# A change to a kernel

A Trainium2 kernel in raw Bass. Each change is traced through the code before it is run; then its result is given, and at the end why.

## The inputs

From the reference program:

~~~python
kernel_name = 'mk_gnn_ffn_d1_gnn_r8_9b7e7c'
~~~

The reference program's inputs, by name, type and shape:

~~~text
x: float32 [1250, 768]
src: int32 [21250]
dst: int32 [21250]
L0_gnn_W1: float32 [1024, 768]
L0_gnn_att_src1: float32 [8, 128]
L0_gnn_att_dst1: float32 [8, 128]
L0_gnn_b1: float32 [1024]
L0_gnn_W2: float32 [768, 1024]
L0_gnn_att_src2: float32 [1, 768]
L0_gnn_att_dst2: float32 [1, 768]
L0_gnn_b2: float32 [768]
L0_ffn_fc1_w: float32 [384, 768]
L0_ffn_fc1_b: float32 [384]
L0_ffn_fc2_w: float32 [768, 384]
L0_ffn_fc2_b: float32 [768]
L0_ffn_gate_pair: float32 [6, 2, 768]
L0_ffn_atom_in_w: float32 [5, 384, 768]
L0_ffn_atom_in_b: float32 [5, 384]
L0_ffn_atom_out_w: float32 [5, 768, 384]
L0_ffn_atom_out_b: float32 [5, 768]
L0_ffn_balance_bias: float32 [6, 2]
~~~

## The kernel

This version passes the check below. Parts that the changes do not touch are left out, as marked.

~~~python
from contextlib import ExitStack
import concourse.bass as bass
from concourse import mybir
F32 = mybir.dt.float32
F32R = mybir.dt.float32r
F16 = mybir.dt.float16
I32 = mybir.dt.int32
ACT = mybir.ActivationFunctionType
ALU = mybir.AluOpType
RMAX = bass.bass_isa.ReduceOp.max
N, D = 1250, 768
H, C = 8, 128
HC = H * C
FH = 384
NE = 21250
NP = 125
NT = N // NP
NG = NT // 2
GW = 2 * NP
# ... lines 20 to 32 stand in the diff
NCLS, NATOM = 6, 5
TOK = 32
QW = D // 4
UNIT0, PIECE = 256, 128
# ... lines 37 to 45 left out
PIECES = [0, 834, 1667, 2500]
# ... lines 47 to 49 left out
FUSED = NT - 2
# ... lines 51 to 53 left out
WH = HC + 2 * H
THIRDS = ((6, 0, 352), (7, 352, 704), (5, 704, WH))
HALVES = ((6, 0, 512), (7, 512, HC))
LAST_HALVES = ((4, 0, 512), (7, 512, HC))
LOGIT0 = HC - 704
# ... lines 59 to 71 left out
def ds(start, size):
    return bass.ds(start, size)
# ... lines 74 to 109 left out
def gnn_ffn_kernel(nc, x, src_cols, dst_cols, dst_rows, W1, W1T, as1T, ad1T, b1c, W2, W2T, as2T, ad2T,
                   b2, fc1T, fc1b, fc2T, fc2b, gate_pair, atom_inT, atom_inb, atom_outT, atom_outb,
                   balance, out):
    h1_d = nc.dram_tensor("h1_scratch", (N, HC), F32).ap()
    row_d = nc.dram_tensor("src_logit_rows", (H, 2, N), F32).ap()
    lc_d = nc.dram_tensor("log_count_scratch", (N, N), F32).ap()
    rden_d = nc.dram_tensor("reciprocal_scratch", (NT, H, NP), F32).ap()
    ctx = ExitStack()
    with ctx:
        def sb(name, shape, dt=F32, where=ctx):
            return where.enter_context(nc.sbuf_tensor(name, shape, dt))
        def sem(name):
            return ctx.enter_context(nc.semaphore(name))
        ident = sb("ident", [128, 128])
        zeros16 = sb("zeros16", [NP, 128], F16)
# ... lines 125 to 129 left out
        nad1 = sb("nad1", [NP, H, NT])
        nad2 = sb("nad2", [NP, NT])
        b1_sb = sb("b1_sb", [C, H])
        fc1b_sb = sb("fc1b_sb", [128, KF])
# ... lines 134 to 140 stand in the diff
        w_ctx = ExitStack()
        w2n_sb = sb("w2n_sb", [128, KD, HC], F32, w_ctx)
        w_ctx.close()
        w_ctx = ExitStack()
        atom_w = [sb(f"atom_w{i}", [128, KD * FH], F32, w_ctx) for i in range(2)]
        tok_ctx = ExitStack()
        gp = sb("gp", [NCLS, 2, D], F32, tok_ctx)
        tok_ctx.close()
        tok_ctx = ExitStack()
        bo = sb("bo", [NCLS, 2, D], F32, tok_ctx)
        tok_ctx.close()
        tok_ctx = ExitStack()
        cw = sb("cw", [NCLS, 2, D], F32, tok_ctx)
        tok_ctx.close()
        w_ctx.close()
        w_ctx = ExitStack()
        w2_sb = sb("w2_sb", [128, KC, D + 2], F32, w_ctx)
        w_ctx.close()
        w2_lo = sb("w2_lo", [128, KC, D + 2], F32R)
        two_ctx = ExitStack()
        h2_hi = sb("h2_hi", [NP, NT, D], F32R, two_ctx)
        x5 = sb("x5", [NP, D], F32, two_ctx)
        lo_ctx = ExitStack()
        h1Tt_lo = [sb(f"h1Tt_lo{p}", [C, H, NP], F32R, lo_ctx) for p in range(2)]
        rdT = [sb(f"rdT{p}", [C, H, NP], F32, lo_ctx) for p in range(2)]
        lo_ctx.close()
        atom_w.append(sb("atom_w2", [128, KD * FH], F32, two_ctx))
        whole = ExitStack()
        gT = sb("gT", [128, KF, GW], F32, whole)
        whole.close()
        gT_lo = sb("gT_lo", [128, KF, GW], F32R, two_ctx)
        tok_x = sb("tok_x", [NCLS, D], F32, two_ctx)
# ... lines 173 to 179 stand in the diff
        srcf = sb("srcf", [CE, NCH], F32, early)
        dstf = sb("dstf", [CE, NCH], F32, early)
        qa = sb("qa", [CE, NCH], F32, early)
        qb = sb("qb", [CE, NCH], F32, early)
        qc = sb("qc", [CE, NCH], F32, early)
        dsr = sb("dsr", [NS, 2 * CE], I32, early)
        cmin = sb("cmin", [NS, 2], F32, early)
        cmax = sb("cmax", [NS, 2], F32, early)
        tlo = sb("tlo", [NS, NW], F32, early)
        cidx = sb("cidx", [NS, 2, 2], F32, early)
        a2 = sb("a2", [NS, 2, NW], F32, early)
# ... lines 191 to 225 stand in the diff
        whole = ExitStack()
        w1_sb = sb("w1_sb", [128, KD, WH], F32, whole)
        whole.close()
        w1_lo = sb("w1_lo", [128, KD, WH], F32R, p1)
        xn[1] = sb("xn1", [NP, D], F32, p1)
        xT_hi = [sb(f"xT_hi{p}", [128, KD, NP], F32R, p1) for p in range(2)]
        whole = ExitStack()
# ... lines 233 to 240 stand in the diff
        cols = [sb(f"cols{p}", [NP, 2 * H], F32, p1) for p in range(2)]
        p1.close()
        p3 = ExitStack()
        asb = [sb("asb0", [128, 2, N], F32, p3), None]
        L = [sb(f"L{r}", [NP, N], F32, p3) for r in range(RING)]
        PT_lo = [sb(f"PT_lo{p}", [NP, GW], F32R, p3) for p in range(2)]
# ... lines 247 to 255 left out
        once = ExitStack()
        rdA = [sb(f"rdA{p}", [C, H, NP], F32, once) for p in range(2)]
        once.close()
        asb[1] = sb("asb1", [128, 2, N], F32, p3)
        h1p_hi = [sb(f"h1p_hi{q}", [NP, 2, C], F32R, p3) for q in range(2)]
        h1p_lo = [sb(f"h1p_lo{q}", [NP, 2, C], F32R, p3) for q in range(2)]
        PT_hi = [sb(f"PT_hi{p}", [NP, 2, GW], F32R, p3) for p in range(2)]
        PT_diff = [sb(f"PT_diff{p}", [NP, GW], F32R, p3) for p in range(2)]
        pad3 = sb("pad3", [128, 476], F32, p3)
        PT = [sb(f"PT{s}", [NP, NT, GW], F32, p3) for s in range(2)]
        once = ExitStack()
        sb("pad_hT", [C, (H - 1) * N], F32, once)
        wrow2 = sb("wrow2", [2, HC], F32, once)
        once.close()
        hT = sb("hT", [C, H, N], F32, p3)
        p3.close()
        p4 = ExitStack()
        w2_ctx = ExitStack()
        w2_hi = sb("w2_hi", [128, KC, D + 2], F32R, w2_ctx)
        w2_ctx.close()
        x2 = [sb(f"x2_{j}", [NP, D], F32, p4) for j in range(2)]
        fc1_sb = sb("fc1_sb", [128, KD, FH], F32, p4)
        whole = ExitStack()
        fc2_sb = sb("fc2_sb", [128, KF, D], F32, whole)
        whole.close()
# ... lines 281 to 314 left out
        PT5_hi = sb("PT5_hi", [NP, NT, GW], F32R, p4)
        PT5_lo = sb("PT5_lo", [NP, NT, GW], F32R, p4)
# ... lines 317 to 319 left out
        gT_hi = sb("gT_hi", [128, KF, GW], F32R, p4)
        p4.close()
        bank = [ctx.enter_context(nc.psum_tensor(f"bank{b}", [128, 512], F32)) for b in range(8)]
# ... lines 323 to 333 left out
        logit_full, logit_rows, column_full, logit_done, h1_full, h1_out = (
            sem(n) for n in ("logit_full", "logit_rows", "column_full", "logit_done", "h1_full", "h1_out"))
        h1_stored = [sem(f"h1_stored{p}") for p in range(2)]
        rows_stored = sem("rows_stored")
# ... lines 338 to 346 stand in the diff
        nmr_ready, asb_first = sem("nmr_ready"), sem("asb_first")
        as1c_out, row1_full, row1_out = sem("as1c_out"), sem("row1_full"), sem("row1_out")
        head_first = sem("head_first")
# ... lines 350 to 384 left out
        def _(sp):
# ... lines 386 to 388 left out
            def store_lc(t):
                sp.wait_ge(lc_done, t + 1)
                flat = lc_d.rearrange("n m -> (n m)")[t * NP * N:(t + 1) * NP * N]
                for a, b in ROWS:
                    sp.dma_start(flat.rearrange("(w p r) -> p w r", w=SUB, p=NP)[a:b, :, :],
                                 LCw[t % 2][a:b, :].rearrange("p (w r) -> p w r", w=SUB)).then_inc(lc_stored[t % 2], 16)
# ... lines 395 to 430 left out
            def load_logits(q, h, b):
                c0, c1 = PIECES[b:b + 2]
                row = row_d[ds(h, 1), :, :].rearrange("a b n -> a (b n)")[:, c0:c1]
                sp.dma_start(asb[q][:, :, :].rearrange("p b n -> p (b n)")[:, c0:c1],
                             row.to_broadcast([128, c1 - c0])).then_inc(asb_in[q], 16)
# ... lines 436 to 531 left out
            sp.dma_start(b2_sb[:, :], b2.to_broadcast([128, D])).then_inc(bias_in, 16)
            sp.dma_start(fc2b_sb[:, :], fc2b.to_broadcast([128, D])).then_inc(bias_in, 16)
# ... lines 534 to 567 left out
            for a, b in ROWS:
                sp.dma_start(out[N - GW + a:N - GW + b, :], x2f[0][a:b, :]).then_inc(out_stored[0], 16)
            sp.wait_ge(out_done[1], NG)
            for a, b in ROWS:
                sp.dma_start(out[N - NP + a:N - NP + b, 0:HALF], x2f[1][a:b, 0:HALF]).then_inc(out_stored[1], 16)
            sp.wait_ge(out_done[1], NG + 1)
            sp.dma_start(out[N - NP:N - NP + CUT, HALF:D], x2f[1][0:CUT, HALF:D]).then_inc(out_stored[1], 16)
# ... lines 575 to 578 left out
        def _(pool):
            pool.memset(ident[:, :], 0.0).then_inc(consts_made, 1)
            pool.wait_ge(consts_made, 1)
            pool.affine_select(out=ident[:, :], in_=ident[:, :], compare_op=ALU.not_equal, fill=1.0,
# ... lines 583 to 595 stand in the diff
                          allow_small_or_imprecise_dtypes=True).then_inc(consts_made, 1)
            pool.memset(powers[:, 0:1], -0.5).then_inc(powers_set, 1)
            pool.memset(powers[:, 1:4], 0.5).then_inc(powers_set, 1)
            def scale_by_sums(t):
                p = t % 2
                pool.wait_ge(sq_ready, t)
                pool.tensor_scalar(var[p][:, :], mv[p][:, 1:2], 1.0 / D, LN_EPS, ALU.mult, ALU.add).then_inc(rstd_ready, 1)
                pool.wait_ge(rstd_ready, 2 * t)
                pool.tensor_tensor(rstd[:, t:t + 1], var[p][:, :], powers[:, 0:1], ALU.pow).then_inc(rstd_ready, 1)
                if t not in CENTRED:
                    pool.wait_ge(rstd_ready, 2 * t + 1)
                    pool.wait_ge(xn_ready, 1)
                    pool.tensor_scalar(nmr[p][:, :], stats[p][:, 0, 0:1], rstd[:, t:t + 1], None, ALU.mult
# ... lines 609 to 619 left out
            pool.dma_start(row_d[:, :, ROWN:N], rows1[:, :, ROWN:N]).then_inc(rows_stored, 16)
# ... lines 621 to 623 left out
            def add_bias(n):
                pool.wait_ge(x5_in, TWO * (n + 1))
                pool.tensor_tensor(x5[:, :], x5[:, :], b2_sb[0:NP, :], ALU.add).then_inc(xb_done, 1)
            def start_out(n):
# ... lines 628 to 630 left out
                pool.tensor_tensor(x2f[j][:, :], x2[j][:, :], fc2b_sb[0:NP, :], ALU.add).then_inc(x2f_done[j], 1)
# ... lines 632 to 675 left out
        def _(act):
# ... lines 677 to 681 left out
            for k in range(0, KD, 2):
                act.dma_start(w1_sb[:, k:k + 2, 0:HC], W1T.rearrange("(k p) n -> p k n", p=128)[:, k:k + 2, :]
# ... lines 684 to 691 left out
            def first_turned():
                act.wait_ge(xt_full, 1)
                act.copy(xT_first[:, 0:4, :], bank[3][:, 0:4 * NP].rearrange("p (k n) -> p k n", k=4))
                act.copy(xT_first[:, 4:6, :], bank[4][:, 0:2 * NP].rearrange("p (k n) -> p k n", k=2)
# ... lines 696 to 704 left out
                act.copy(xT_hi[p][:, 4:6, :], bank[4][:, 0:2 * NP].rearrange("p (k n) -> p k n", k=2)
                         ).then_inc(xT_ready, 1)
            def log_counts(t):
# ... lines 708 to 714 stand in the diff
            def features_out(t):
                act.wait_ge(h1_full, t + 1)
                freed(act, h1_stored[t % 2], TWO * (t // 2))
                pieces = THIRDS if t < FUSED else LAST_HALVES if t == NT - 1 else HALVES
# ... lines 719 to 725 left out
                for b, c0, c1 in pieces:
                    c1 = min(c1, HC)
                    c = act.activation(h1st[t % 2][:, c0:c1], bank[b][0:NP, 0:c1 - c0], ACT.Copy, scale=scale)
                    if c0 != pieces[-1][1]:
# ... lines 730 to 760 left out
            def store_h1(t):
                act.wait_ge(h1_out, t + 1)
                for a, b in ROWS:
                    act.dma_start(h1_d[t * NP + a:t * NP + b, :], h1st[t % 2][a:b, :]).then_inc(h1_stored[t % 2], 16)
# ... lines 765 to 770 left out
            for k in range(KD):
                act.wait_ge(w1_in[k // 2], 16)
                act.copy(w1_hi[:, k, 0:HC], w1_sb[:, k, 0:HC]).then_inc(w1_hi_done, 1)
# ... lines 774 to 819 left out
            def evac(hh, k, first=False, last=False):
# ... lines 821 to 824 left out
                for b in range(5):
# ... lines 826 to 829 left out
                    if b == PART // 2 and not (first and k - lag < NG):
# ... lines 831 to 833 left out
                        act.copy(PT[(k - lag) % 2][:, PART + 1, :], turned[0:NP, GW:2 * GW]).then_inc(tb_evac, 1)
                    else:
                        act.copy(PT[(k - lag) % 2][:, 2 * b:2 * b + 2, :],
                                 turned[0:NP, 0:2 * GW].rearrange("p (s n) -> p s n", s=2)).then_inc(tb_evac, 1)
# ... lines 838 to 851 left out
            def sums_out(hh, k, first=False, last=False):
# ... lines 853 to 861 left out
                act.copy(hT[:, ds(h, 1), g * GW:(g + 1) * GW].rearrange("c h n -> c (h n)"),
                         bank[2 + (k - lag) % 2][:, 0:GW]).then_inc(agg_out, 1)
# ... lines 864 to 897 left out
            def tile_of_hT(p, i):
# ... lines 899 to 901 left out
                act.copy(h1Tt_hi[p][:, :, :], hT[:, :, ds((2 * i + p) * NP, NP)]).then_inc(tile_ready, 1)
# ... lines 903 to 938 left out
            def evac_5(i, first=False):
                for b in range(5):
# ... lines 941 to 943 left out
                    act.copy(PT5_hi[:, 2 * b:2 * b + 2, :],
                             bank[T5BANK[i][b]][0:NP, 0:2 * GW].rearrange("p (s n) -> p s n", s=2)).then_inc(tb_evac, 1)
# ... lines 946 to 984 left out
            def units_out(part):
                for c in range(0, len(UNITS[part]), 4):
                    rows, at0 = TOK * min(4, len(UNITS[part]) - c), c // 4 * PIECE
                    last = act.copy(pre[0:rows, at0:at0 + PIECE], bank[7][0:rows, UNIT0 + at0:UNIT0 + at0 + PIECE])
                last.then_inc(pre_done, 1)
# ... lines 990 to 1039 left out
            act.dma_start(out[N - NP + CUT:N, HALF:D], x2f[1][CUT:NP, HALF:D]).then_inc(out_stored[1], 16)
        @block.tensor
        def _(pe):
            def keep_busy(count):
                for _ in range(count):
                    pe.transpose(bank[3][:, 0:128], ident[:, :], ident[:, :])
            def spans_turned():
# ... lines 1047 to 1068 stand in the diff
                for b in range(3):
                    pe.matmul(bank[b][0:NP, 0:CLOSE], zeros16[:, 0:NP],
# ... lines 1071 to 1086 stand in the diff
            def turn(t):
                pe.wait_ge(xn_ready, t + 1)
                freed(pe, xT_ready, t)
                freed(pe, rows_out, t - 2)
                for k in range(KD):
                    b, c = (3, k) if k < 4 else (4, k - 4)
                    mm = pe.transpose(bank[b][:, c * NP:(c + 1) * NP], xn[t % 2][:, k * 128:(k + 1) * 128],
                                      ident[0:NP, 0:NP])
# ... lines 1095 to 1104 left out
            def logit_columns(t):
                pe.wait_ge(logit_rows, NT - FUSED)
                alone(pe)
                c0 = COLUMN0 + 2 * H * (t - FUSED)
                pe.transpose(bank[5][0:NP, c0:c0 + 2 * H], tile_rows[t % 2][:, :], ident[0:2 * H, 0:2 * H]
                             ).then_inc(column_full, 1)
            def logit_turn(t):
# ... lines 1112 to 1116 left out
                pe.transpose(bank[4][0:H, TURNED:TURNED + NP], cols[t % 2][:, 0:H], ident[0:NP, 0:NP]
                             ).then_inc(rows_full, 1)
            def spread_last(j):
                pe.wait_ge(as1c_out, j + 1)
                pe.wait_ge(xT_ready, NT)
                if j == 0:
                    pe.wait_ge(h1_out, FUSED)
                    pe.transpose(bank[3][0:NP, NP:2 * NP], cols[ROWT % 2][:, 0:1].to_broadcast([NP, NP]), ident[0:NP, 0:NP])
# ... lines 1125 to 1128 left out
            def products(t, parts=(0, 1, 2), pieces=None, count=None):
                whole = pieces in (None, THIRDS[2:])
# ... lines 1131 to 1169 left out
            def first_products():
                pe.wait_ge(xT_ready, 1)
                for k in range(KD):
                    pe.wait_ge(w1_in[k // 2], 16)
                    for b, c0, c1 in THIRDS:
                        c1 = min(c1, HC)
# ... lines 1176 to 1253 left out
            def turn_reciprocals(hh, k, first=False, last=False):
# ... lines 1255 to 1263 left out
                pe.transpose(bank[4][0:t1 - t0, 0:NP], rden[q][:, t0:t1], ident[0:NP, 0:NP]).then_inc(rden_turned, 1)
# ... lines 1265 to 1534 left out
            def ffn_down_last():
                terms = ((gT_hi, fc2_hi, gelu_done, 2 * (NG - 1) + 1), (gT_hi, fc2_lo, None, 0),
                         (gT_lo, fc2_hi, gelu_lower, NG))
                for ms in ((0, 1), (2,)):
                    for b in range(2):
                        for part, (rows, weights, made, before) in enumerate(terms):
                            for m in ms:
                                if made is not None and b == 0:
                                    pe.wait_ge(made, before + m + 1)
# ... lines 1544 to 1589 left out
        def _(dve):
            def first_statistics():
# ... lines 1592 to 1595 left out
                dve.wait_ge(stat_step, 1)
                alone(dve)
                dve.bn_aggr(mv[0][:, :], stats[0][:, :, :]).then_inc(stat_step, 1)
# ... lines 1599 to 1605 stand in the diff
            dve.tensor_reduce(cmax[:, :], chunks, mybir.AxisListType.X, ALU.max).then_inc(span_step, 1)
            dve.wait_ge(span_step, 2)
            dve.wait_ge(consts_made, 7)
            for j in range(2):
                s = dve.tensor_scalar(a2[:, j, :], tlo[:, :], float(WD - 1), cmin[:, j:j + 1], ALU.add, ALU.is_ge)
            s.then_inc(span_step, 1)
            dve.wait_ge(span_step, 3)
            for j in range(2):
                s = dve.scalar_tensor_tensor(a3[:, j, :], tlo[:, :], cmax[:, j:j + 1], a2[:, j, :], ALU.is_le, ALU.mult)
            s.then_inc(span_step, 1)
            dve.wait_ge(span_step, 4)
            for e in range(2):
                s = dve.tensor_scalar(v0[:, e, :], a3[:, 0, :], cidx[:, e, 0:1], None, ALU.mult)
            s.then_inc(span_step, 1)
            dve.wait_ge(span_step, 5)
            for e in range(2):
                s = dve.scalar_tensor_tensor(vv[:, e * NW:(e + 1) * NW], a3[:, 1, :], cidx[:, e, 1:2], v0[:, e, :],
                                             ALU.mult, ALU.max)
# ... lines 1624 to 1651 stand in the diff
                ins.then_inc(plan_step, 1)
                dve.wait_ge(plan_step, planned[0])
            then(dve.tensor_scalar(flat(nf), first, 1.0, -1.0, ALU.max, ALU.mult))
            then(dve.tensor_reduce(st[:, :], nf[:, :, :], mybir.AxisListType.X, ALU.min))
            then(dve.tensor_tensor(off[0][:, :, :], nf[:, :, :], wide(st), ALU.subtract))
            then(dve.tensor_scalar(flat(off[1]), flat(off[0]), 15.0, None, ALU.min))
            then(dve.tensor_tensor(sw[:, :, :], off[1][:, :, :], wide(st), ALU.add))
            then(dve.tensor_tensor(flat(need[0]), last, flat(sw), ALU.subtract))
# ... lines 1660 to 1701 stand in the diff
            def mend(t):
                dve.wait_ge(ln_done, t + 1)
                v = LCw[t % 2][:, :]
                dve.scalar_tensor_tensor(v, v, 1e30, v, ALU.mult, ALU.min).then_inc(lc_done, 1)
            def first_column_out():
                dve.wait_ge(first_logits, 1)
                dve.wait_ge(rstd_ready, 1)
                dve.tensor_scalar(cols[0][:, 0:H], bank[5][0:NP, LOGIT0:LOGIT0 + H], rstd[:, 0:1], None, ALU.mult)
                dve.tensor_scalar(nad1[:, :, 0], bank[5][0:NP, LOGIT0 + H:LOGIT0 + 2 * H], rstd[:, 0:1], SLOPE - 1.0,
                                  ALU.mult, ALU.mult).then_inc(col_done, 1)
            def column_scaled(t):
                dve.wait_ge(h1_out, t + 1)
                dve.tensor_scalar(nad1[:, :, t], cols[t % 2][:, H:2 * H], SLOPE - 1.0, None, ALU.mult).then_inc(col_done, 1)
            def rows_of(t):
# ... lines 1716 to 1718 left out
                dve.tensor_scalar(rows1[:, 1, t * NP:(t + 1) * NP], turned, SLOPE, None, ALU.mult).then_inc(rows_out, 1)
# ... lines 1720 to 1724 left out
            def last_rows():
                dve.wait_ge(logit_rows, NT - FUSED)
                for t in range(FUSED, NT):
                    source = tile_rows[t - FUSED][0:H, :]
                    dve.tensor_copy(rows1[:, 0, t * NP:(t + 1) * NP], source)
                    dve.tensor_scalar(rows1[:, 1, t * NP:(t + 1) * NP], source, SLOPE, None, ALU.mult
# ... lines 1731 to 1736 left out
            def logit_columns_out(t):
                j = t - FUSED
                c0 = COLUMN0 + 2 * H * j
                dve.wait_ge(column_full, NT - FUSED)
                dve.tensor_copy(as1c[:, j:j + 1], bank[5][0:NP, c0:c0 + 1]).then_inc(as1c_out, 1)
                dve.tensor_scalar(nad1[:, :, t], bank[5][0:NP, c0 + H:c0 + 2 * H], SLOPE - 1.0, None, ALU.mult
                                  ).then_inc(logit_done, 1)
            def row_last(j):
                dve.wait_ge(row1_full, j + 1)
                spread_tiles = ((ROWT, NP), (FUSED, 0)) if j == 0 else ((NT - 1, 0),)
                for t, c0 in spread_tiles:
                    dve.tensor_copy(asb[0][0:NP, 0, t * NP:(t + 1) * NP], bank[3 + j][0:NP, c0:c0 + NP])
                    r = dve.tensor_scalar(asb[0][0:NP, 1, t * NP:(t + 1) * NP], bank[3 + j][0:NP, c0:c0 + NP], SLOPE, None,
                                          ALU.mult)
# ... lines 1751 to 1755 left out
                    r = dve.tensor_copy(wrow2[:, c * 256:(c + 1) * 256], bank[4][32 * c:32 * c + 2, 0:256])
                r.then_inc(watt_done, 1)
            def watt2_out():
                dve.wait_ge(wattp, 4)
# ... lines 1760 to 1766 stand in the diff
            ahead = one_hots(0, *plan_of(0))
            dve.wait_ge(attz_set, 1)
            dve.wait_ge(att1_in, 16 * 2)
            spread = attz[:, :, :].rearrange("c h m -> c (h m)")
# ... lines 1771 to 1774 left out
            for k in range(KD):
# ... lines 1776 to 1780 left out
                dve.tensor_tensor(w1_lo[:, k, 0:HC], w1_sb[:, k, 0:HC], w1_hi[:, k, 0:HC].bitcast(F32),
# ... lines 1782 to 1790 left out
            dve.tensor_copy(w1_hi[:, :, HC:WH], turned).then_inc(watt_done, 1)
            dve.wait_ge(watt_done, 2)
            dve.tensor_tensor(w1_lo[:, :, HC:WH], turned, w1_hi[:, :, HC:WH].bitcast(F32), ALU.subtract
# ... lines 1794 to 1837 left out
            def reciprocals(hh, k, first=False, last=False):
# ... lines 1839 to 1843 left out
                dve.tensor_scalar(dn[q][:, t0:t1], den[q][:, t0:t1], EPS, None, ALU.add).then_inc(dn_done, 1)
                dve.wait_ge(dn_done, m + 1)
                dve.reciprocal(rden[q][:, t0:t1], dn[q][:, t0:t1]).then_inc(rden_ready, 1)
            def logits(hh, k, first=False, last=False):
                if last:
                    return
                for tiles in blocks(k, first):
                    for s in tiles:
# ... lines 1852 to 1861 left out
                        dve.scalar_tensor_tensor(L[s % RING][:, :], asb[q][0:NP, 1, :],
                                                 nad1[:, ds(h, 1), t:t + 1].rearrange("p h t -> p (h t)"),
                                                 asb[q][0:NP, 0, :], ALU.add, ALU.max).then_inc(stt_done, 1)
# ... lines 1865 to 1909 left out
            def scale(p, i):
# ... lines 1911 to 1917 left out
                dve.tensor_tensor(part, part, by[p][:, :, :], ALU.mult).then_inc(scaled, 1)
# ... lines 1919 to 1933 left out
            def h2_out(p, i):
                t = 2 * i + p
                dve.wait_ge(h2a_done, t + 1)
                last = bank[2 * p + 1]
# ... lines 1938 to 1944 left out
            def row_of(source, count, start, width):
                dve.wait_ge(row_full, count)
                dve.tensor_copy(as2[:, ds(start, width)], source[0:NP, 0:width]).then_inc(row_out, 1)
# ... lines 1948 to 1979 left out
            def reciprocals_5(i):
                dve.wait_ge(exp_done, NG * H + 2 * i + 2)
                dve.tensor_scalar(dn5[:, :], den5[:, :], EPS, None, ALU.add).then_inc(dn_done, 1)
                dve.wait_ge(dn_done, BATCHES + i + 1)
                dve.reciprocal(rden5[:, :], dn5[:, :]).then_inc(rden_ready, 1)
            def mask_5(n):
# ... lines 1986 to 1995 left out
                dve.tensor_scalar(nm5[:, j:j + 1], mx5[:, j:j + 1], FLOOR, -1.0, ALU.max, ALU.mult).then_inc(nm_ready, 1)
            def norm_5(i, j, first=False):
# ... lines 1998 to 2016 left out
                dve.tensor_scalar(var5[j][:, :], mv5[j][:, 1:2], LN_EPS, None, ALU.add).then_inc(ln_step, 1)
# ... lines 2018 to 2020 left out
                dve.tensor_scalar(y5[j][:, :], x2[j][:, :], mv5[j][:, 0:1], rstd5[j][:, 0:1],
                                  ALU.subtract, ALU.mult).then_inc(y_ready, 1)
# ... lines 2023 to 2158 left out
def kernel(**inputs):
# ... lines 2160 to 2192 left out
    for name, value in fed.items():
        value = np.ascontiguousarray(value)
        arrays[f"in_{name}"] = value
        args.append(nc.dram_tensor(f"in_{name}", value.shape, mybir.dt.from_np(value.dtype), kind="ExternalInput").ap())
# ... lines 2197 to 2200 left out
~~~

## The check

Each version is built for the chip and then run in the instruction-level simulator with its race detector on. The run must end, and the outputs must be finite and agree with the reference within bounds. A version can fail by a data race, a semaphore race, a deadlock, NaN or inf, wrong values, a read of memory that it has not written, or a refusal by the build. The simulator fills memory that was never written with NaN and refuses most reads of bytes that still belong to an earlier tile.

## Change 1, to the kernel above

~~~diff
--- before.py
+++ after.py
@@ -20,13 +20,15 @@
 CE = 125
 NCH = NE // CE
 NS = NCH // 2
-SUB = 5
+SUB = 10
+HW = SUB // 2
 NW = NT * SUB
-WD = N // NW
-TRIP = 3
+WD = 13
+TRIP = 2
 VISIT = 2 * TRIP - 1
 NTRIP = (NCH + VISIT - 1) // VISIT
-COLS = 2 * NCH + 4
+SPAN = NCH + 2
+PAIRS = 2 * SPAN
 CLOSE = 16
 KD, KC, KF = D // 128, HC // 128, FH // 128
 HALF = D // 2
@@ -134,7 +136,7 @@
         tiny = sb("tiny", [NP, 1])
         powers = sb("powers", [NP, 4])
         as1c = sb("as1c", [NP, 2])
-        plan = sb("plan", [1, 2 * NT], I32)
+        plan = sb("plan", [1, 4 * NT], I32)
         w_ctx = ExitStack()
         w1n_sb = sb("w1n_sb", [C, H, D], F32, w_ctx)
         w_ctx.close()
@@ -173,7 +175,7 @@
         tokT = sb("tokT", [128, KD, TOK], F32, two_ctx)
         two_ctx.close()
         early = ExitStack()
-        pad0 = sb("pad0", [NP, 6 * N], F32, early)
+        pad0 = sb("pad0", [NP, 5 * N + 512], F32, early)
         wrow1 = sb("wrow1", [2 * H, D], F32, early)
         srci = sb("srci", [CE, NCH], I32, early)
         dsti = sb("dsti", [CE, NCH], I32, early)
@@ -191,35 +193,35 @@
         a3 = sb("a3", [NS, 2, NW], F32, early)
         v0 = sb("v0", [NS, 2, NW], F32, early)
         vv = sb("vv", [NS, 2 * NW], F32, early)
-        vm = sb("vm", [2 * NW, 1], F32, early)
-        sixteens = sb("sixteens", [1, SUB], F32, early)
-        nf = sb("nf", [1, NT, SUB], F32, early)
-        st = sb("st", [1, NT], F32, early)
-        off = [sb(f"off{i}", [1, NT, SUB], F32, early) for i in range(2)]
-        sw = sb("sw", [1, NT, SUB], F32, early)
-        need = [sb(f"need{i}", [1, NT, SUB], F32, early) for i in range(4)]
-        offw = sb("offw", [1, NT, SUB], F32, early)
+        vm = sb("vm", [NW, 2], F32, early)
+        sixteens = sb("sixteens", [1, HW], F32, early)
+        nf = sb("nf", [1, 2 * NT, HW], F32, early)
+        st = sb("st", [1, 2 * NT], F32, early)
+        off = [sb(f"off{i}", [1, 2 * NT, HW], F32, early) for i in range(2)]
+        sw = sb("sw", [1, 2 * NT, HW], F32, early)
+        need = [sb(f"need{i}", [1, 2 * NT, HW], F32, early) for i in range(4)]
+        offw = sb("offw", [1, 2 * NT, HW], F32, early)
         trip = sb("trip", [1, NT], F32, early)
-        trip2 = sb("trip2", [1, NT], F32, early)
+        trip2 = sb("trip2", [1, NT, 2], F32, early)
         run = [sb(f"run{i}", [1, 20], F32, early) for i in range(5)]
-        packed = sb("packed", [1, 2 * NT], F32, early)
+        packed = sb("packed", [1, 4 * NT], F32, early)
+        rcol = sb("rcol", [CE, 2, SPAN], F32, early)
+        gcol = sb("gcol", [CE, 2, SPAN], F32, early)
         early.close()
         LC = sb("LC", [NP, NT, N])
         p1 = ExitStack()
         iota2 = sb("iota2", [CE, SUB * NP, 2], F16, p1)
-        gcol = sb("gcol", [CE, COLS], F32, p1)
-        r16 = sb("r16", [CE, COLS], F16, p1)
-        g16 = [sb(f"g16_{p}", [CE, COLS], F16, p1) for p in range(2)]
-        hotk = [sb(f"hotk{w}", [CE, TRIP, NP, 2], F16, p1) for w in range(SUB)]
-        hotr = [sb(f"hotr{w}", [CE, TRIP, GW, 2], F16, p1) for w in range(SUB)]
-        LCw = [sb("LCw0", [NP, SUB * GW], F32, p1)]
+        pad_hot = sb("pad_hot", [CE, 160], F32, p1)
+        rg16 = [None, sb("rg16_1", [CE, 2, PAIRS, 2], F16, p1)]
+        hot = [sb(f"hot{w}", [CE, 2, TRIP, NP, 2], F16, p1) for w in range(SUB)]
+        LCw = [sb("LCw0", [NP, N], F32, p1)]
         xin = [sb("xin0", [NP, D], F32, p1)]
         stats = [sb(f"stats{p}", [NP, 2, 6], F32, p1) for p in range(2)]
         mv = [sb(f"mv{p}", [NP, 2], F32, p1) for p in range(2)]
         var = [sb(f"var{p}", [NP, 1], F32, p1) for p in range(2)]
         rstd = sb("rstd", [NP, NT], F32, p1)
         nmr = [sb(f"nmr{p}", [NP, 1], F32, p1) for p in range(2)]
-        LCw.append(sb("LCw1", [NP, SUB * GW], F32, p1))
+        LCw.append(sb("LCw1", [NP, N], F32, p1))
         xin.append(sb("xin1", [NP, D], F32, p1))
         xn = [sb("xn0", [NP, D], F32, p1), None]
         w1_hi = sb("w1_hi", [128, KD, WH], F32R, p1)
@@ -233,8 +235,13 @@
         xT = [sb(f"xT{p}", [128, KD, NP], F32, whole) for p in range(2)]
         whole.close()
         xT_lo = [sb(f"xT_lo{p}", [128, KD, NP], F32R, p1) for p in range(2)]
-        xT_first = sb("xT_first", [128, KD, NP], F32, p1)
-        h1st = [sb(f"h1st{p}", [NP, HC], F32, p1) for p in range(2)]
+        rg16[0] = sb("rg16_0", [CE, 2, PAIRS, 2], F16, p1)
+        pad_rg = sb("pad_rg", [CE, 56], F32, p1)
+        h1st = [sb("h1st0", [NP, HC], F32, p1)]
+        whole = ExitStack()
+        xT_first = sb("xT_first", [128, KD, NP], F32, whole)
+        whole.close()
+        h1st.append(sb("h1st1", [NP, HC], F32, p1))
         rows1 = sb("rows1", [H, 2, N], F32, p1)
         early_exp = sb("early_exp", [NP, 1], F32, p1)
         tile_rows = [sb(f"tile_rows{p}", [2 * H, NP], F32, p1) for p in range(2)]
@@ -338,9 +345,9 @@
         col_done, rows_full, rows_out = sem("col_done"), sem("rows_full"), sem("rows_out")
         span_step, span_turned, edge_step, plan_ready = (
             sem(n) for n in ("span_step", "span_turned", "edge_step", "plan_ready"))
-        plan_step, g16_set = sem("plan_step"), sem("g16_set")
-        hot_ready = [sem(f"hot_ready{w}") for w in range(SUB)]
-        hot_used = [sem(f"hot_used{w}") for w in range(SUB)]
+        plan_step, g16_set, pads_set = sem("plan_step"), sem("g16_set"), sem("pads_set")
+        hot_ready = [sem(f"hot_ready{v}") for v in range(HW)]
+        hot_used = [sem(f"hot_used{v}") for v in range(HW)]
         cnt_full, ln_done, lc_done = (sem(n) for n in ("cnt_full", "ln_done", "lc_done"))
         lc_in = [sem(f"lc_in{g}") for g in range(NG)]
         lc_stored = [sem(f"lc_stored{p}") for p in range(2)]
@@ -583,13 +590,14 @@
                                base=0, pattern=[[-1, 128]], channel_multiplier=1).then_inc(consts_made, 1)
             pool.memset(zeros16[:, :], 0.0).then_inc(consts_made, 1)
             pool.memset(tiny[:, :], 2.0 ** -60).then_inc(consts_made, 1)
-            pool.iota(tlo[:, :], pattern=[[WD, NW]], base=0, channel_multiplier=0,
+            pool.iota(tlo[:, :].rearrange("p (v e) -> p v e", e=2), pattern=[[2 * WD - 1, NW // 2], [WD - 1, 2]],
+                      base=0, channel_multiplier=0,
                       allow_small_or_imprecise_dtypes=True).then_inc(consts_made, 1)
             pool.iota(cidx[:, 0, :], pattern=[[-1, 2]], base=NCH, channel_multiplier=-2,
                       allow_small_or_imprecise_dtypes=True).then_inc(consts_made, 1)
             pool.iota(cidx[:, 1, :], pattern=[[1, 2]], base=1, channel_multiplier=2,
                       allow_small_or_imprecise_dtypes=True).then_inc(consts_made, 1)
-            for w in range(SUB):
+            for w in range(HW):
                 pool.memset(sixteens[:, w:w + 1], float(16 ** w)).then_inc(consts_made, 1)
             for j in range(2):
                 pool.iota(iota2[:, :, j], pattern=[[1, SUB * NP]], base=0, channel_multiplier=0,
@@ -708,7 +716,7 @@
                 act.wait_ge(cnt_full, t + 1)
                 freed(act, lc_stored[t % 2], TWO * (t // 2))
                 for b in range(3):
-                    c0, c1 = b * 2 * GW, min((b + 1) * 2 * GW, SUB * GW)
+                    c0, c1 = b * 2 * GW, min((b + 1) * 2 * GW, N)
                     last = act.activation(LCw[t % 2][:, c0:c1], bank[b][0:NP, 0:c1 - c0], ACT.Ln,
                                           bias=tiny[:, 0:1], scale=2.0)
                 last.then_inc(ln_done, 1)
@@ -1047,22 +1055,21 @@
                 pe.wait_ge(consts_made, 2)
                 keep_busy(26)
                 pe.wait_ge(span_step, 6)
-                pe.transpose(bank[2][0:2 * NW, 0:NS], vv[:, :], ident[0:NS, 0:NS]).then_inc(span_turned, 1)
+                for e in range(2):
+                    mm = pe.transpose(bank[2][0:NW, e * 128:e * 128 + NS], vv[:, e * NW:(e + 1) * NW], ident[0:NS, 0:NS])
+                mm.then_inc(span_turned, 1)
                 keep_busy(8)
                 pe.wait_ge(span_step, 7)
-                pe.transpose(bank[2][0:1, 128:128 + 2 * NW], vm[:, :], ident[0:2 * NW, 0:2 * NW]
-                             ).then_inc(span_turned, 1)
-            def end_of(hot, odd):
-                return hot[:, ds(2 * odd, 1), :, ds(odd, 1)].rearrange("p q n j -> p (q n j)")
+                for e in range(2):
+                    mm = pe.transpose(bank[2][0:1, (2 + e) * 128:(2 + e) * 128 + NW], vm[:, e:e + 1], ident[0:NW, 0:NW])
+                mm.then_inc(span_turned, 1)
             def count_plan(t):
-                aways = pe.value_load(plan[0:1, t:t + 1], min_val=0, max_val=(1 << 4 * SUB) - 1)
-                trips = pe.value_load(plan[0:1, NT + t:NT + t + 1], min_val=1, max_val=(NCH << 15) - 1)
-                start = (trips >> 15).with_bounds(min_val=0, max_val=NCH - 1)
+                trips = pe.value_load(plan[0:1, 2 * (NT + t):2 * (NT + t) + 1], min_val=1, max_val=(NCH << 16) - 1)
                 count = (trips & 63).with_bounds(min_val=1, max_val=NTRIP)
-                before = ((trips >> 6) & 511).with_bounds(min_val=0, max_val=NT * NTRIP)
-                return aways, start, count, before
+                before = ((trips >> 6) & 1023).with_bounds(min_val=0, max_val=NT * NTRIP)
+                return count, before
             def count_edges(t, plan_of_t):
-                aways, start, count, before = plan_of_t
+                count, before = plan_of_t
                 freed(pe, ln_done, t)
                 if t == NT - 1:
                     pe.wait_ge(ln_done, NT - 1)
@@ -1071,16 +1078,14 @@
                               iota2[:, :, :].rearrange("p r j -> p (r j)")[:, 0:CLOSE],
                               start=True, stop=False, skip_group_check=True)
                 with pe.Fori(0, count) as c:
-                    for w in range(SUB):
-                        out = bank[w // 2][0:NP, (w % 2) * GW:(w % 2 + 1) * GW]
-                        odd = ((start + (aways >> (4 * w)) + c) & 1).with_bounds(min_val=0, max_val=1)
-                        pe.wait_ge(hot_ready[w], before + c + 1)
-                        for q, j in ((0, 1), (1, 0), (1, 1), (2, 0)):
-                            pe.matmul(out, hotk[w][:, q, :, j], hotr[w][:, q, :, j], start=False, stop=True,
-                                      skip_group_check=True)
-                        mm = pe.matmul(out, end_of(hotk[w], odd), end_of(hotr[w], odd), start=False, stop=True,
-                                       skip_group_check=True)
-                        mm.then_inc(hot_used[w], 1)
+                    for v in range(HW):
+                        pe.wait_ge(hot_ready[v], before + c + 1)
+                        for w in (2 * v, 2 * v + 1):
+                            out = bank[w // 4][0:NP, (w % 4) * NP:(w % 4 + 1) * NP]
+                            for q, j in ((0, 0), (0, 1), (1, 0)):
+                                mm = pe.matmul(out, hot[w][:, 1, q, :, j], hot[w][:, 0, q, :, j], start=False, stop=True,
+                                               skip_group_check=True)
+                        mm.then_inc(hot_used[v], 1)
                 pe.matmul(bank[0][0:NP, 0:CLOSE], zeros16[:, 0:NP],
                           iota2[:, :, :].rearrange("p r j -> p (r j)")[:, 0:CLOSE],
                           start=False, stop=True, skip_group_check=True).then_inc(cnt_full, 1)
@@ -1599,7 +1604,18 @@
                 dve.wait_ge(stat_step, 2)
                 dve.tensor_scalar(nmr[0][:, :], mv[0][:, 0:1], -1.0, None, ALU.mult).then_inc(stat_step, 1)
                 dve.tensor_scalar(var[0][:, :], mv[0][:, 1:2], LN_EPS, None, ALU.add).then_inc(stat_step, 1)
+            def two_copies(v):
+                flat = v[:, :, :].rearrange("p c s -> p (c s)")
+                return flat[:, 1:1 + 2 * (SPAN - 1)].rearrange("p (c s) -> p c s", c=2)[:, :, 0:NCH]
+            def twice(v):
+                return v[:, :].unsqueeze(1).to_broadcast([CE, 2, NCH])
+            def pairs_of(p, kind):
+                return rg16[p][:, kind, :, :].rearrange("p (c i) j -> p c i j", c=2)[:, :, 0:SPAN // 2, :]
             dve.memset(attz[:, :, :], 0.0).then_inc(attz_set, 1)
+            dve.memset(gcol[:, :, :], -1.0).then_inc(pads_set, 1)
+            dve.memset(rcol[:, :, :], 0.0).then_inc(pads_set, 1)
+            for p in range(2):
+                dve.memset(rg16[p][:, :, :, :], -1.0).then_inc(pads_set, 1)
             dve.wait_ge(edges_in, 3 * TWO)
             chunks = dsr[:, :].rearrange("s (j e) -> s j e", j=2)
             dve.tensor_reduce(cmin[:, :], chunks, mybir.AxisListType.X, ALU.min).then_inc(span_step, 1)
@@ -1624,28 +1640,31 @@
             s.then_inc(span_step, 1)
             first_statistics()
             dve.wait_ge(span_turned, 1)
-            dve.tensor_reduce(vm[:, :], bank[2][0:2 * NW, 0:NS], mybir.AxisListType.X, ALU.max).then_inc(span_step, 1)
+            dve.tensor_reduce(vm[:, :], bank[2][0:NW, 0:2 * 128].rearrange("p (e s) -> p e s", e=2)[:, :, 0:NS],
+                              mybir.AxisListType.X, ALU.max).then_inc(span_step, 1)
             dve.tensor_copy(srcf[:, :], srci[:, :])
             dve.tensor_copy(dstf[:, :], dsti[:, :]).then_inc(edge_step, 1)
             dve.wait_ge(edge_step, 1)
-            dve.tensor_scalar(qa[:, :], srcf[:, :], 1.0 / GW, 0.5 / GW - 0.5, ALU.mult, ALU.add).then_inc(edge_step, 1)
+            dve.tensor_scalar(qa[:, :], srcf[:, :], 1.0 / NP, 0.5 / NP - 0.5, ALU.mult, ALU.add).then_inc(edge_step, 1)
             dve.wait_ge(edge_step, 2)
             dve.tensor_scalar(qb[:, :], qa[:, :], 1.5 * 2.0 ** 23, None, ALU.add).then_inc(edge_step, 1)
             dve.wait_ge(edge_step, 3)
             dve.tensor_scalar(qc[:, :], qb[:, :], -1.5 * 2.0 ** 23, None, ALU.add).then_inc(edge_step, 1)
-            dve.memset(gcol[:, NCH:COLS], -1.0)
-            dve.memset(r16[:, NCH:COLS], 0.0)
             for i in range(5):
                 dve.memset(run[i][:, :], 0.0).then_inc(hot_used[i], 1)
             dve.wait_ge(edge_step, 4)
-            dve.scalar_tensor_tensor(r16[:, 0:NCH], qc[:, :], -float(GW), srcf[:, :], ALU.mult, ALU.add
+            dve.wait_ge(pads_set, 4)
+            dve.scalar_tensor_tensor(two_copies(rcol), twice(qc), -float(NP), twice(srcf), ALU.mult, ALU.add
                                      ).then_inc(edge_step, 1)
-            dve.scalar_tensor_tensor(gcol[:, 0:NCH], dstf[:, :], float(SUB), qc[:, :], ALU.mult, ALU.add
+            dve.scalar_tensor_tensor(two_copies(gcol), twice(dstf), float(SUB), twice(qc), ALU.mult, ALU.add
                                      ).then_inc(edge_step, 1)
+            dve.wait_ge(edge_step, 5)
+            for p in range(2):
+                dve.tensor_copy(pairs_of(p, 0), rcol[:, :, :].rearrange("p c (i j) -> p c i j", j=2)).then_inc(edge_step, 1)
             dve.wait_ge(span_turned, 2)
-            first, last = bank[2][0:1, 128:128 + NW], bank[2][0:1, 128 + NW:128 + 2 * NW]
+            first, last = bank[2][0:1, 256:256 + NW], bank[2][0:1, 384:384 + NW]
             flat = lambda v: v[:, :, :].rearrange("a t w -> a (t w)")
-            wide = lambda v: v[:, :].unsqueeze(2).to_broadcast([1, NT, SUB])
+            wide = lambda v: v[:, :].unsqueeze(2).to_broadcast([1, 2 * NT, HW])
             planned = [0]
             def then(ins):
                 planned[0] += 1
@@ -1660,42 +1679,48 @@
             then(dve.tensor_scalar(flat(need[1]), flat(need[0]), 1.0 / VISIT, (VISIT // 2 - NCH) / VISIT, ALU.mult, ALU.add))
             then(dve.tensor_scalar(flat(need[2]), flat(need[1]), 1.5 * 2.0 ** 23, None, ALU.add))
             then(dve.tensor_scalar(flat(need[3]), flat(need[2]), -1.5 * 2.0 ** 23, 1.0, ALU.add, ALU.max))
-            then(dve.tensor_reduce(run[0][:, 9:19], need[3][:, :, :], mybir.AxisListType.X, ALU.max))
+            then(dve.tensor_reduce(run[0][:, 9:19], flat(need[3]).rearrange("a (t w) -> a t w", t=NT), mybir.AxisListType.X, ALU.max))
             for i, shift in enumerate((1, 2, 4, 8)):
                 then(dve.tensor_tensor(run[i + 1][:, 8:18], run[i][:, 8:18], run[i][:, 8 - shift:18 - shift], ALU.add))
             then(dve.scalar_tensor_tensor(trip[:, :], run[4][:, 8:18], 64.0, run[0][:, 9:19], ALU.mult, ALU.add))
-            then(dve.scalar_tensor_tensor(trip2[:, :], st[:, :], 2.0 ** 15, trip[:, :], ALU.mult, ALU.add))
+            then(dve.scalar_tensor_tensor(trip2[:, :, :], st[:, :].rearrange("a (t e) -> a t e", e=2), 2.0 ** 16,
+                                          trip[:, :].unsqueeze(2).to_broadcast([1, NT, 2]), ALU.mult, ALU.add))
             dve.wait_ge(consts_made, 12)
             then(dve.tensor_tensor(offw[:, :, :], off[1][:, :, :],
-                                   sixteens[:, :].unsqueeze(1).to_broadcast([1, NT, SUB]), ALU.mult))
-            dve.tensor_scalar(packed[:, NT:2 * NT], trip2[:, :], NCH * 2.0 ** 15, None, ALU.add)
-            then(dve.tensor_reduce(packed[:, 0:NT], offw[:, :, :], mybir.AxisListType.X, ALU.add))
+                                   sixteens[:, :].unsqueeze(1).to_broadcast([1, 2 * NT, HW]), ALU.mult))
+            dve.tensor_scalar(packed[:, 2 * NT:4 * NT], flat(trip2), NCH * 2.0 ** 16, None, ALU.add)
+            then(dve.tensor_reduce(packed[:, 0:2 * NT], offw[:, :, :], mybir.AxisListType.X, ALU.add))
             dve.tensor_copy(plan[:, :], packed[:, :]).then_inc(plan_ready, 1)
             def local_rows(t):
-                dve.tensor_scalar(g16[t % 2][:, :], gcol[:, :], -float(t * SUB * NP), None, ALU.add).then_inc(g16_set, 1)
+                dve.tensor_scalar(pairs_of(t % 2, 1), gcol[:, :, :].rearrange("p c (i j) -> p c i j", j=2), -float(t * N), None,
+                                  ALU.add).then_inc(g16_set, 1)
             def plan_of(t):
-                aways = dve.value_load(plan[0:1, t:t + 1], min_val=0, max_val=(1 << 4 * SUB) - 1)
-                trips = dve.value_load(plan[0:1, NT + t:NT + t + 1], min_val=1, max_val=(NCH << 15) - 1)
+                aways = [dve.value_load(plan[0:1, 2 * t + e:2 * t + e + 1], min_val=0, max_val=(1 << 4 * HW) - 1)
+                         for e in range(2)]
+                trips = [dve.value_load(plan[0:1, 2 * (NT + t) + e:2 * (NT + t) + e + 1], min_val=1, max_val=(NCH << 16) - 1)
+                         for e in range(2)]
                 return aways, trips
             def one_hots(t, aways, trips):
-                start = (trips >> 15).with_bounds(min_val=0, max_val=NCH - 1)
-                count = (trips & 63).with_bounds(min_val=1, max_val=NTRIP)
-                before = ((trips >> 6) & 511).with_bounds(min_val=0, max_val=NT * NTRIP)
+                count = (trips[0] & 63).with_bounds(min_val=1, max_val=NTRIP)
+                before = ((trips[0] >> 6) & 1023).with_bounds(min_val=0, max_val=NT * NTRIP)
                 dve.wait_ge(g16_set, t + 1)
                 with dve.Fori(0, count) as c:
-                    for w in range(SUB):
-                        away = ((aways >> (4 * w)) & 15).with_bounds(min_val=0, max_val=15)
-                        pair = ((start + away + VISIT * c) >> 1).with_bounds(min_val=0, max_val=COLS // 2 - TRIP)
-                        dve.wait_ge(hot_used[w], before + c + 1)
-                        dve.tensor_tensor(hotr[w][:, :, :, :],
-                                          iota2[:, 0:GW, :].unsqueeze(1).to_broadcast([CE, TRIP, GW, 2]),
-                                          r16[:, ds(2 * pair, 2 * TRIP)].rearrange("p (q j) -> p q j", j=2)
-                                          .unsqueeze(2).to_broadcast([CE, TRIP, GW, 2]), ALU.is_equal)
-                        dve.tensor_tensor(hotk[w][:, :, :, :],
-                                          iota2[:, w * NP:(w + 1) * NP, :].unsqueeze(1).to_broadcast([CE, TRIP, NP, 2]),
-                                          g16[t % 2][:, ds(2 * pair, 2 * TRIP)].rearrange("p (q j) -> p q j", j=2)
-                                          .unsqueeze(2).to_broadcast([CE, TRIP, NP, 2]), ALU.is_equal
-                                          ).then_inc(hot_ready[w], 1)
+                    for v in range(HW):
+                        dve.wait_ge(hot_used[v], before + c + 1)
+                        for w in (2 * v, 2 * v + 1):
+                            start, away = trips[w // HW] >> 16, (aways[w // HW] >> (4 * (w % HW))) & 15
+                            after = start + away + VISIT * c + 1
+                            pair = ((after >> 1) + (after & 1) * SPAN).with_bounds(min_val=0, max_val=PAIRS - TRIP)
+                            dve.tensor_tensor(hot[w][:, 0, :, :, :],
+                                              iota2[:, 0:NP, :].unsqueeze(1).to_broadcast([CE, TRIP, NP, 2]),
+                                              rg16[t % 2][:, 0, ds(pair, TRIP), :].unsqueeze(2)
+                                              .to_broadcast([CE, TRIP, NP, 2]), ALU.is_equal)
+                            made = dve.tensor_tensor(hot[w][:, 1, :, :, :],
+                                                     iota2[:, w * NP:(w + 1) * NP, :].unsqueeze(1)
+                                                     .to_broadcast([CE, TRIP, NP, 2]),
+                                                     rg16[t % 2][:, 1, ds(pair, TRIP), :].unsqueeze(2)
+                                                     .to_broadcast([CE, TRIP, NP, 2]), ALU.is_equal)
+                        made.then_inc(hot_ready[v], 1)
                 if t + 1 < NT:
                     local_rows(t + 1)
                     return plan_of(t + 1)
@@ -1760,7 +1785,7 @@
                 both = bank[4][:, 0:2 * KC].rearrange("p (k c) -> p k c", k=KC)
                 dve.tensor_copy(watt2[:, :, :], both).then_inc(watt_done, 1)
                 dve.tensor_copy(w2_sb[:, :, D:D + 2], both).then_inc(watt_done, 1)
-            dve.wait_ge(edge_step, 6)
+            dve.wait_ge(edge_step, 8)
             local_rows(0)
             dve.wait_ge(plan_ready, 1)
             dve.wait_ge(consts_made, 14)
~~~

### Trace

1. Diff order.
- Constants: `SUB` 10, `HW` 5, `NW` 100, `WD` 13, `TRIP` 2, `VISIT` 3, `NTRIP` (170+2)//3 = 57, `SPAN` 172, `PAIRS` 344.
- `plan` doubles to 40 ints. `pad0` shrinks to 6762 floats.
- The planning tiles take a half-tile axis. `vm` is [100, 2]. `gcol` moves into `early`, beside the new `rcol`.
- `hotk`/`hotr` become `hot[w]`, `r16`/`g16` become `rg16[p]`, and `xT_first` overlays `h1st1`.
- Semaphores: `pads_set` is new; `hot_ready`/`hot_used` stay at five.
- Pool: `tlo` gets a two-level pattern; `sixteens` loops over `HW`.
- ACT: the log bound is `N`.
- PE: two transposes per stage, a smaller plan, three products per window.
- DVE: pads, two shifted copies, split plan, new pair index, `edge_step` 8.

2. Do the windows cover every destination? Row id is `dst*10 + q`, with q = src // 125. Window w of a tile holds ids 125w..125w+124: w=0 is dst 0..12, w=1 is 12..24, w=2 is 25..37, w=3 is 37..49. The pattern `[[2*WD-1, NW//2], [WD-1, 2]]` gives 0, 12, 25, 37, up to 1237, and each reaches 12 further. The last ends at 1249. Coverage is exact.

3. Is the quotient right? `qa` is q + (r+0.5)/125 - 0.5, between q-0.496 and q+0.496, so the magic-number rounding gives q. `rcol` is 0..124. `gcol - t*N` is exact in F16 for 0..1249; a value above 2048 rounds but cannot fall to 1249, and a negative one matches no iota entry.

4. Span transposes. `vv` is [85, 200]; each half is [85, 100], turned into `bank[2][0:100, e*128 : e*128+85]`. The reduce reads [100, 2, 85] into `vm` [100, 2] and raises `span_step` to 7. PE waits for 7, then puts [1, 100] at columns 256 and 384, exactly where `first` and `last` read. One increment on the second transpose suffices: the Trainium skill's TensorE page says matmuls complete in program order. DVE reads only after `span_turned` 2.

5. Plan arithmetic. `need[1]` is (n+1)/3, so n=1,2,3 round to 1 and n=4 (5/3) to 2: a correct ceiling. `before` reaches at most 9*57 = 513, hence the 10-bit mask; count 57 fits six bits; the start is therefore at bit 16. The largest packed value is below 170*65536 = 11141120, under 2^24, thus exact in fp32. `aways` is 20 bits. Flat order is (2t+e)*5 + w', equal to 10t + w, matching `w // HW` and `w % HW`. `plan` holds aways at 2t+e and trips at 20+2t+e, which `plan_of` indexes; PE's `count_plan` loads only the trips at 20+2t.

6. Shifted copies. Flat elements 1..342 split in two of 171. Copy 0 puts chunk i at slot i+1; copy 1 starts at flat 172, so chunk i is at slot i. In pairs, copy 0 index i holds chunks 2i-1, 2i, and copy 1 holds 2i, 2i+1. In `rg16`, copy 0 sits at pairs 0..85 and copy 1 at 172..257.
For s = 0: after = 1, pair = 0 + 172, chunks 0,1,2,3. For s = 3: after = 4, pair = 2, chunks 3,4,5,6. The products take `(0,0), (0,1), (1,0)`: chunks s, s+1, s+2. The next trip starts at s+3, so nothing is counted twice.

7. Can an overshooting window reach copy 1 from copy 0? The start plus away is at most 169 and 3c at most 168, so after is at most 338. Copy 0 then reads pairs up to 170, below 172. Copy 1 reaches at most 168 + 172 = 340 and 341. All of these are inside the bound 342, and every pair from 86 to 171 and from 258 on still holds the -1 memset. Zero contribution.

8. Are those pads ordered? Four `pads_set` increments (gcol, rcol, two rg16) meet `dve.wait_ge(pads_set, 4)` ahead of the two copies. `edge_step` goes 1, 2, 3, 4, rcol 5, gcol 6, then two `tensor_copy` 7 and 8. The copies wait for 5, which is rcol. `local_rows(0)` waits for 8, so gcol is complete. `one_hots` waits for `g16_set` t+1. No read meets unwritten bytes: all 344 pairs of both kinds are set.

9. Handshake. The `run[i]` memsets put `hot_used[v]` at 1. Trip c waits for before+c+1, and PE adds one per trip after the last product of window 2v+1. PE waits for `hot_ready[v]` at before+c+1, raised by the last of four DVE operations. Trip 0 uses 1 and 1; at tile 9 with before B both sides expect B+1. VectorE is strict FIFO, so the fourth operation's increment follows the other three.

10. PSUM. Window w writes bank w//4, columns (w%4)*125: w=3 ends at 500, w=4 opens bank 1, w=8 and 9 fill bank 2 columns 0..249. The opening products with `start=True` on the three banks clear their bits over all four quadrants, so first writes overwrite and later ones add. Count is at least 1, so every column is written. ACT reads 0..500, 500..1000 and 1000..1250 in step. The store maps (w, p, r) to (125w+p)*125 + r = dst*1250 + src. The matrix is right.

11. Operand shapes: `hot[w][:, 0]` is [125, 2, 125, 2]; both inputs broadcast to the same. The F16 operands have stride 2 within a product, 125 by 125. `pairs_of` and the gcol view are both [125, 2, 86, 2]. `two_copies` against `twice` is [125, 2, 170]. All are SBUF and legal. `consts_made` keeps its count, since `sixteens` still has five memsets.

12. Does `LC` overwrite `gcol` while it lives? `early` shares the start of `LC`, whose tile is 5000 bytes. Rounding each tensor up to 32 bytes, wrow1 is at 27072..30144, rcol at 44512..45888, gcol at 45888..47264. That is tile 9's area, whose contents can exist only after tile 9 is counted, hence after `local_rows(9)`. wrow1 now dips into tile 5, but it serves the attention weights consumed before that tile. The load lines are left out.

13. Overlays in `p1`. With the same rounding, the old hot section is 28576 bytes and the new is 5024+640+2752+20160 = 28576, so `LCw0` keeps its place. `asb0` now lies over iota2, rg16_1 and hot[0]; formerly over iota2, gcol, r16, g16 and three hotk, also used through tile 9. The ordering demanded is of the same kind, though the waits of these loads are left out. `rg16_0` plus pad is 2976 against 3008, so later tiles move by 32 bytes. `plan` grows by about 64; the total cannot be formed.

14. `xT_first` under `h1st1`. ACT first writes `h1st[1]` in `features_out(1)`, behind `act.wait_ge(h1_full, t + 1)` with value 2. PE raises that after tile 1's products, which reuse bank 5 after tile 0's logits, so the tile 0 reads are finished. Some readers are left out.

15. Weighing. The counting logic, the bit fields, pads, banks and handshakes all agree. The riskiest new access is `ds(pair, TRIP)` past the real chunks, closed by the maximum after of 338 and the -1 memset under `pads_set`. What remains is the unseen ordering of overlays and the small growth in space. The forecast is a pass.

Verdict before the run: it passes the check (chance of passing: 80 in 100).

### Result

The version passed the check. It also gave the right result on a Trainium2 chip.

## Why change 1 passed

A near version failed with a data race:

~~~text
RaceCondition: Single-core race (core 0)
WRITE(rg16) without proper synchronization with prior op READ(rg16) which is DVE instruction #56, but this WRITE is only synchronized with DVE instructions through #54.
Prior Instruction I-6609 : DVE TensorTensor out=[dt.float16@hot0_set+500:[[1000, 125], [1, 500]]] in=[dt.float16@iota2_set:[[2500, 125], [0, 2], [1, 250]], dt.float16@rg16_set:R[DVE_tmp_6614][[1376, 125], [2, 2], [0, 125], [1, 2]]] op=AluOpType.is_equal 
[cut]
~~~

From that version to this one (the hunks that bear on the fault; 4 others are left out):

~~~diff
--- before.py
+++ after.py
@@ -207,10 +207,11 @@
         packed = sb("packed", [1, 4 * NT], F32, early)
         rcol = sb("rcol", [CE, 2, SPAN], F32, early)
+        gcol = sb("gcol", [CE, 2, SPAN], F32, early)
         early.close()
         LC = sb("LC", [NP, NT, N])
         p1 = ExitStack()
         iota2 = sb("iota2", [CE, SUB * NP, 2], F16, p1)
-        gcol = sb("gcol", [CE, 2, SPAN], F32, p1)
-        pad_hot = sb("pad_hot", [CE, 504], F32, p1)
+        pad_hot = sb("pad_hot", [CE, 160], F32, p1)
+        rg16 = [None, sb("rg16_1", [CE, 2, PAIRS, 2], F16, p1)]
         hot = [sb(f"hot{w}", [CE, 2, TRIP, NP, 2], F16, p1) for w in range(SUB)]
         LCw = [sb("LCw0", [NP, N], F32, p1)]
@@ -235,5 +236,5 @@
         whole.close()
         xT_lo = [sb(f"xT_lo{p}", [128, KD, NP], F32R, p1) for p in range(2)]
-        rg16 = sb("rg16", [CE, 2, PAIRS, 2], F16, p1)
+        rg16[0] = sb("rg16_0", [CE, 2, PAIRS, 2], F16, p1)
         pad_rg = sb("pad_rg", [CE, 56], F32, p1)
         h1st = [sb("h1st0", [NP, HC], F32, p1)]
@@ -1609,10 +1610,11 @@
             def twice(v):
                 return v[:, :].unsqueeze(1).to_broadcast([CE, 2, NCH])
-            def pairs_of(kind):
-                return rg16[:, kind, :, :].rearrange("p (c i) j -> p c i j", c=2)[:, :, 0:SPAN // 2, :]
+            def pairs_of(p, kind):
+                return rg16[p][:, kind, :, :].rearrange("p (c i) j -> p c i j", c=2)[:, :, 0:SPAN // 2, :]
             dve.memset(attz[:, :, :], 0.0).then_inc(attz_set, 1)
             dve.memset(gcol[:, :, :], -1.0).then_inc(pads_set, 1)
             dve.memset(rcol[:, :, :], 0.0).then_inc(pads_set, 1)
-            dve.memset(rg16[:, :, :, :], -1.0).then_inc(pads_set, 1)
+            for p in range(2):
+                dve.memset(rg16[p][:, :, :, :], -1.0).then_inc(pads_set, 1)
             dve.wait_ge(edges_in, 3 * TWO)
             chunks = dsr[:, :].rearrange("s (j e) -> s j e", j=2)
@@ -1690,5 +1693,5 @@
             dve.tensor_copy(plan[:, :], packed[:, :]).then_inc(plan_ready, 1)
             def local_rows(t):
-                dve.tensor_scalar(pairs_of(1), gcol[:, :, :].rearrange("p c (i j) -> p c i j", j=2), -float(t * N), None,
+                dve.tensor_scalar(pairs_of(t % 2, 1), gcol[:, :, :].rearrange("p c (i j) -> p c i j", j=2), -float(t * N), None,
                                   ALU.add).then_inc(g16_set, 1)
             def plan_of(t):
@@ -1711,10 +1714,11 @@
                             dve.tensor_tensor(hot[w][:, 0, :, :, :],
                                               iota2[:, 0:NP, :].unsqueeze(1).to_broadcast([CE, TRIP, NP, 2]),
-                                              rg16[:, 0, ds(pair, TRIP), :].unsqueeze(2).to_broadcast([CE, TRIP, NP, 2]),
-                                              ALU.is_equal)
+                                              rg16[t % 2][:, 0, ds(pair, TRIP), :].unsqueeze(2)
+                                              .to_broadcast([CE, TRIP, NP, 2]), ALU.is_equal)
                             made = dve.tensor_tensor(hot[w][:, 1, :, :, :],
-                                                     iota2[:, w * NP:(w + 1) * NP, :].unsqueeze(1).to_broadcast([CE, TRIP, NP, 2]),
-                                                     rg16[:, 1, ds(pair, TRIP), :].unsqueeze(2).to_broadcast([CE, TRIP, NP, 2]),
-                                                     ALU.is_equal)
+                                                     iota2[:, w * NP:(w + 1) * NP, :].unsqueeze(1)
+                                                     .to_broadcast([CE, TRIP, NP, 2]),
+                                                     rg16[t % 2][:, 1, ds(pair, TRIP), :].unsqueeze(2)
+                                                     .to_broadcast([CE, TRIP, NP, 2]), ALU.is_equal)
                         made.then_inc(hot_ready[v], 1)
                 if t + 1 < NT:
~~~

The easiest break is the table rewritten for the next tile while its readers may still be running. In the near version `local_rows(t + 1)` rewrote kind 1 of the single `rg16` right after the loop of `one_hots(t)`, with no wait on those comparisons. The message names the prior read: the TensorTensor writing `hot0_set+500`, i.e. `hot[0][:, 1]`, DVE #56, while the write is synchronized only through #54. The writer is likely that `tensor_scalar`, since the message cuts it off.

Here `pairs_of(t % 2, 1)` sends tile t+1's rows to the other table, last read for tile t-1. Those reads are ordered: their instructions precede or carry `made.then_inc(hot_ready[v], 1)`, PE waits for it before its products raise `hot_used[v]`, and in tile t's first trip, `dve.wait_ge(hot_used[v], before + c + 1)` for all five v covers every trip of tile t-1. The `ALU.max` with 1.0 that makes `need[3]` keeps every count at 1 or more; `min_val=1` only states that bound. The starting kernel's `g16[t % 2]` had the same protection.

The rule comes from the message: queue order on DVE does not order a write after an earlier read for the checker. The VectorE page warns only about read-after-write on the same engine.

The trace in hindsight. Partly reached. Steps 8 and 9 gave the `g16_set` and `hot_used` waits, but no step asked whether `local_rows(t + 1)` may overwrite a table still being read, the one risk the near version shows. Step 12 is false in "That is tile 9's area": `rcol` starts at 44512, and tile 9 starts at 45000, so its first 488 bytes lie in tile 8; `gcol`, at 45888, does lie in tile 9. Steps 12, 13 and 14 rested partly on left-out lines (the LC loads, the `asb0` waits, the `xT_first` readers and bank 5 reuse). The pass settles the overlays and the space for this build in the simulator; the chip run gave the right result.

To carry over. When a table is rewritten per tile on the engine that reads it, find the wait that covers the last reads of the same copy; with two copies by parity, check that the previous tile's handshake is waited for before the rewrite.
